# A change to a kernel

A Trainium2 kernel in Tile. Each change is traced through the code before it is run; then its result is given, and at the end why.

## The inputs

From the reference program:

~~~python
kernel_name = 'mk_hybrid_d1_jaxref_r8_52dbc0'
~~~

The reference program's inputs, by name, type and shape:

~~~text
L0_attn_a_x: float32 [4, 1024, 128]
L0_attn_a_Wq: float32 [128, 128]
L0_attn_a_Wk: float32 [128, 128]
L0_attn_a_Wv: float32 [128, 128]
L0_attn_a_Wo: float32 [128, 128]
L0_attn_b_ln_g: float32 [128]
L0_attn_b_ln_b: float32 [128]
L0_attn_b_W_in: float32 [128, 512]
L0_attn_b_conv_w: float32 [256, 4]
L0_attn_b_conv_b: float32 [256]
L0_attn_b_W_xp: float32 [256, 40]
L0_attn_b_W_dt: float32 [8, 256]
L0_attn_b_b_dt: float32 [256]
L0_attn_b_A_log: float32 [256, 16]
L0_attn_b_D_param: float32 [256]
L0_attn_b_W_out: float32 [256, 128]
L0_attn_b_res_scale: float32 [1]
L0_ffn_k0: bool [256, 512]
L0_ffn_k1: bool [512, 512]
L0_ffn_k2: bool [512, 128]
L0_ffn_s0: float32 []
L0_ffn_s1: float32 []
L0_ffn_s2: float32 []
~~~

## The kernel

This version passes the check below. Parts that the changes do not touch are left out, as marked.

~~~python
from contextlib import ExitStack, contextmanager
from itertools import chain
import concourse.bass as bass
import concourse.tile as tile
from concourse import bass_utils, mybir
from concourse._compat import with_exitstack
F32 = mybir.dt.float32
BF16 = mybir.dt.bfloat16
I32 = mybir.dt.int32
U8 = mybir.dt.uint8
F32R = mybir.dt.float32r
AF = mybir.ActivationFunctionType
ALU = mybir.AluOpType
AX = mybir.AxisListType
PSUM = bass.MemoryType.PSUM
P = 128
B, T, C = 4, 1024, 128
NP = B // 2
R = 64
NT = T // R
H, HD = 16, 8
W = 32
# ... lines 23 to 25 left out
FF = 512
E, N, DC, DR = 256, 16, 4, 8
NH = E // P
CH = 512
@with_exitstack
def hybrid_kernel(ctx: ExitStack, tc: tile.TileContext, x, Wq, Wk, Wv, Wo, ln_g, ln_b, W_in, conv_w,
# ... lines 32 to 34 left out
    class InOrder:
        def __init__(self, engine):
            self.engine = engine
# ... lines 38 to 42 left out
    ve, te, sc, gp = (InOrder(e) for e in (nc.vector, nc.tensor, nc.scalar, nc.gpsimd))
    const = ctx.enter_context(tc.tile_pool(name="const", bufs=1))
    xpool = ctx.enter_context(tc.tile_pool(name="xpool", bufs=1))
    small = ctx.enter_context(tc.tile_pool(name="small", bufs=4))
    dram = ctx.enter_context(tc.tile_pool(name="dram", bufs=1, space=bass.MemoryType.DRAM))
    pools = []
    def bank(name):
        return pools[-1].tile([P, CH], F32, tag="ps", name=name)
    @contextmanager
    def banks(n):
        with tc.tile_pool(name=f"psum{len(pools)}", bufs=n, space=PSUM) as pool:
            pools.append(pool)
            yield
            pools.pop()
    xs = []
    for bp in range(NP):
# ... lines 59 to 61 left out
        for bp in range(NP):
# ... lines 63 to 69 left out
    ident = const.tile([P, P], F32, name="ident")
# ... lines 71 to 73 left out
    spread = const.tile([P, N, P], BF16, name="spread")
    def tables():
        with tc.tile_pool(name="setup", bufs=1) as setup:
# ... lines 77 to 104 left out
    def ln_stats(src, name):
        st = small.tile([P, 4, 6], F32, tag="st", name=f"st_{name}")
        mv = small.tile([P, 4, 2], F32, tag="mv", name=f"mv_{name}")
        for i in range(4):
            ve.bn_stats(st[:, i, :], src[:, i, :])
            ve.bn_aggr(mv[:, i, :], st[:, i, :])
        rs = small.tile([P, 4], F32, tag="rs", name=f"rs_{name}")
        gp.tensor_scalar_add(rs, mv[:, :, 1:2].rearrange("p m o -> p (m o)"), EPS)
        gp.tensor_tensor(rs, rs, minus_half, ALU.pow)
        return mv, rs
    def ln_apply(dst, src, stats, name):
        mv, rs = stats
        nm = small.tile([P, 4], F32, tag="nm", name=f"nm_{name}")
        ve.scalar_tensor_tensor(nm, mv[:, :, 0:1].rearrange("p m o -> p (m o)"), -1.0, rs, ALU.mult, ALU.mult)
        for i in range(4):
            sc.activation(dst[:, i, :], src[:, i, :], AF.Identity, bias=nm[:, i : i + 1], scale=rs[:, i : i + 1])
    def attention(actx):
        wp = actx.enter_context(tc.tile_pool(name="attw", bufs=1))
        ap2 = actx.enter_context(tc.tile_pool(name="att2", bufs=2))
# ... lines 124 to 126 left out
        tiles = [(bp, m) for bp in range(NP) for m in range(NT)]
# ... lines 128 to 144 left out
        def weights_in():
            wt = spare("wt")
            for i in range(4):
                te.transpose(wt[:, i * C : (i + 1) * C], wsrc[i], ident)
            sc.copy(wqkv.rearrange("p i c -> p (i c)"), wt[:, : 3 * C])
            sc.copy(woT, wt[:, 3 * C :])
        rs = wp.tile([P, NP, NT], F32, name="rs_a")
        nm = wp.tile([P, NP, NT], F32, name="nm_a")
        def stats(bp, c):
            ms = slice(4 * c, 4 * c + 4)
            st = small.tile([P, 4, 6], F32, tag="sta", name=f"sta{bp}_{c}", bufs=2)
            mv = small.tile([P, 4, 2], F32, tag="mva", name=f"mva{bp}_{c}", bufs=2)
            for i in range(4):
                ve.bn_stats(st[:, i, :], xs[bp][:, 4 * c + i, :])
                ve.bn_aggr(mv[:, i, :], st[:, i, :])
            sd = small.tile([P, 4], F32, tag="sda", name=f"sda{bp}_{c}", bufs=2)
            sc.activation(sd, mv[:, :, 1:2].rearrange("p m o -> p (m o)"), AF.Sqrt, bias=eps_t)
            ve.reciprocal(rs[:, bp, ms], sd)
            ve.scalar_tensor_tensor(
                nm[:, bp, ms], mv[:, :, 0:1].rearrange("p m o -> p (m o)"), -1.0, rs[:, bp, ms], ALU.mult, ALU.mult
            )
        kv = [ap2.tile([P, NT, 2 * C], F32, name=f"kv{bp}", tag="kv") for bp in range(NP)]
        vS = [ap2.tile([P, C, NT], F32, name=f"vS{bp}", tag="vS") for bp in range(NP)]
        prep = {}
        def prep_steps(cc):
            bp, c = divmod(cc, NT // 4)
            xn = ap2.tile([P, 4, C], F32, name=f"xn{cc}", tag="xn")
            for i in range(4):
                m = 4 * c + i
                sc.activation(
                    xn[:, i, :], xs[bp][:, m, :], AF.Identity, bias=nm[:, bp, m : m + 1], scale=rs[:, bp, m : m + 1]
                )
            tp = spare(f"tp{cc}")
            for i in range(4):
                te.transpose(tp[:, i * P : (i + 1) * P], xn[:, i, :], ident)
            yield
            xnT = ap2.tile([P, CH], F32, name=f"xnT{cc}", tag="xnT")
            sc.copy(xnT, tp)
            pq, pk = spare(f"pq{cc}"), spare(f"pk{cc}")
            te.matmul(pq, wqkv[:, 0, :], xnT, start=True, stop=True)
            te.matmul(pk, wqkv[:, 1, :], xnT, start=True, stop=True)
            def project(i):
                pn = spare(f"pn{cc}_{i}")
                te.matmul(
                    pn[:, : 3 * C], xnT[:, i * P : (i + 1) * P], wqkv.rearrange("p i c -> p (i c)"),
# ... lines 190 to 192 left out
            qs = ap2.tile([P, 4, C], F32, name=f"qs{cc}", tag="qs")
            def keep_rows(i, pn):
                m = 4 * c + i
                sc.copy(qs[:, i], pn[:, :C])
                sc.copy(kv[bp][:, m], pn[:, C : 3 * C])
                sc.copy(vS[bp][:, :, m], pn[:, 2 * C : 3 * C])
            yield
            qT = ap3.tile([P, CH], F32, name=f"qT{cc}", tag="qT")
            sc.copy(qT, pq)
            kT = ap2.tile([P, CH], F32, name=f"kT{cc}", tag="kT")
            sc.copy(kT, pk)
            kx = kxs[cc % 2]
            for h in range(H):
                rows = slice(h * HD, (h + 1) * HD)
                nc.sync.dma_start(kx[rows, :, h % HB, :], kT[rows, :].rearrange("p (t x) -> p t x", t=4))
            for i0 in (0, 2):
                pn = project(i0), project(i0 + 1)
                yield
                keep_rows(i0, pn[0])
                keep_rows(i0 + 1, pn[1])
            vd = dram.tile([4, P, C], F32, name=f"vd{cc}")
            nc.sync.dma_start(vd.rearrange("t p c -> p t c"), kv[bp][:, 4 * c : 4 * c + 4, C:])
            vr = ap2.tile([P, 16, C], F32, name=f"vr{cc}", tag="vr")
# ... lines 216 to 220 left out
        S, E, rdens, win, prods, prodv, ew, psum, outs = ({} for _ in range(9))
        def scores(i):
            bp, m = tiles[i]
            qT, kx, _, _ = prep[i // 4]
# ... lines 225 to 227 left out
            for g in range(4):
                rows = slice(g * W, (g + 1) * W)
                for hf in range(2):
                    ch = slice(hf * 64, hf * 64 + 64)
                    heads = slice(hf * HB, (hf + 1) * HB)
                    q = qT[ch, q0 + g * W : q0 + (g + 1) * W]
                    te.matmul(
                        ps[rows, heads, 0, :], q, kx[ch, i % 4, :, g * W : (g + 1) * W], start=True, stop=True
                    )
                    if g % 2:
                        before = kx[ch, i % 4, :, (g - 1) * W : g * W]
                    elif m:
                        before = before_tile[ch, :, (g + 1) * W : (g + 2) * W]
                    else:
                        continue
                    te.matmul(ps[rows, heads, 1, :], q, before, start=True, stop=True)
            S[i] = ap2.tile([P, H, W + NT], F32, name=f"S{i}", tag="S")
            sc.copy(S[i][:, :, :W], ps[:, :, 0, :])
        def product(i):
            bp, m = tiles[i]
            if m:
                prods[i] = ap3.tile([P, NT - 1, C], F32, name=f"prod{i}", tag="prod")
                gp.tensor_tensor(
                    prods[i][:, :m], kv[bp][:, :m, :C],
                    prep[i // 4][2][:, i % 4 : i % 4 + 1, :].to_broadcast([P, m, C]), ALU.mult,
                )
        def softmax_scores(i):
            bp, m = tiles[i]
            n = W + m
            ps, s = psum.pop(("s", i)), S[i]
            if m:
                ve.copy_predicated(
                    s[:, :, :W], prev_mask.unsqueeze(1).to_broadcast([P, H, W]), ps[:, :, 1, :]
                )
                ve.tensor_reduce(
                    s[:, :, W:n].rearrange("p h m -> p m h"),
                    prods.pop(i)[:, :m].rearrange("p m (h d) -> p m h d", h=H), AX.X, ALU.add,
                )
            else:
                for g in range(4):
                    rows = slice(g * W, (g + 1) * W)
                    data = ps[rows, :, 1, :] if g % 2 else neg[rows].unsqueeze(2).to_broadcast([W, H, W])
                    ve.copy_predicated(
                        s[rows, :, :W], prev_mask[rows].unsqueeze(1).to_broadcast([W, H, W]), data
# ... lines 272 to 274 left out
            ve.tensor_tensor(s[:, :, :n], s[:, :, :n], mx.unsqueeze(2).to_broadcast([P, H, n]), ALU.subtract)
        def softmax_exp(i):
            n = W + tiles[i][1]
            E[i] = ap2.tile([P, H, W + NT], F32, name=f"E{i}", tag="E")
            sc.activation(E[i][:, :, :n], S.pop(i)[:, :, :n], AF.Exp, scale=SCALE)
        def softmax_sum(i):
            bp, m = tiles[i]
            n = W + m
            den = small.tile([P, H], F32, name=f"den{i}", tag="den")
            ve.tensor_reduce(den, E[i][:, :, :n], AX.X, ALU.add)
            rdens[i] = small.tile([P, H], F32, name=f"rden{i}", tag="rden")
            ve.reciprocal(rdens[i], den)
        def normalise(i):
            bp, m = tiles[i]
            n = W + m
            rden = rdens.pop(i)
            win[i] = ap2.tile([P, H, W], F32, name=f"ew{i}", tag="ew")
            gp.tensor_tensor(win[i], E[i][:, :, :W], rden.unsqueeze(2).to_broadcast([P, H, W]), ALU.mult)
            if m:
                er = E[i][:, :, W:n]
                gp.tensor_tensor(er, er, rden.unsqueeze(2).to_broadcast([P, H, m]), ALU.mult)
                prodv[i] = ap3.tile([P, C, NT - 1], F32, name=f"prodv{i}", tag="prod")
                gp.tensor_tensor(
                    prodv[i][:, :, :m].rearrange("p (h d) m -> p h d m", h=H),
                    vS[bp][:, :, :m].rearrange("p (h d) m -> p h d m", h=H),
                    er.unsqueeze(2).to_broadcast([P, H, HD, m]), ALU.mult,
                )
            del E[i]
        def weights(i):
            pt = spare(f"pt{i}")
            e = win.pop(i).rearrange("p h k -> p (h k)")
            for j in range(4):
                te.transpose(pt[:, j * P : (j + 1) * P], e[:, j * P : (j + 1) * P], ident)
            pt3 = pt.rearrange("p (a q) -> p a q", q=W)
            eo = ap2.tile([P, 16, W], F32, name=f"eo{i}", tag="eo")
            ve.tensor_tensor(eo, pt3, own_t.unsqueeze(1).to_broadcast([P, 16, W]), ALU.mult)
            ep = ap2.tile([P, 16, W], F32, name=f"ep{i}", tag="ep")
            if long(i):
                ve.tensor_tensor(ep, pt3, prev_t.unsqueeze(1).to_broadcast([P, 16, W]), ALU.mult)
            else:
                sc.copy(ep.rearrange("p a q -> p (a q)"), pt)
            ew[i] = eo, ep
        def long(i):
            return tiles[i][1] >= NT // 2
        def weights_before(i):
            if not long(i):
                eo, ep = ew[i]
                gp.tensor_sub(ep, ep, eo)
        def strided(i):
            bp, m = tiles[i]
            if m:
                outs[i] = ap2.tile([P, C], F32, name=f"or{i}", tag="or")
                ve.tensor_reduce(outs[i], prodv.pop(i)[:, :, :m], AX.X, ALU.add)
        def spread_values(i):
            vr = prep[i // 4][3]
            for a in range(4):
                rows = slice(a * W, (a + 1) * W)
                src = vr[rows, i % 4 * 4 : i % 4 * 4 + 4].rearrange("k g (j a d) -> k (g j) a d", j=4, d=HD)
                dst = vbs[i % 4][rows].rearrange("k g (j a d) -> k (g j) a d", j=4, d=HD)
                sc.copy(dst[:, :, a], src[:, :, a])
        def values(i):
            bp, m = tiles[i]
            eo, ep = (t.rearrange("p (j g) q -> p j g q", g=4) for t in ew.pop(i))
            vb, before = vbs[i % 4], vbs[(i - 1) % 4]
            pa = spare(f"pa{i}").rearrange("p (g j q) -> p g j q", g=4, j=4)
            for g in range(4):
                te.matmul(pa[:, g], vb[:, g], eo[:, :, g], start=g == 0, stop=False, skip_group_check=True)
            for g in range(4):
                if g % 2 or m:
                    te.matmul(
                        pa[:, g], vb[:, g - 1] if g % 2 else before[:, g + 1], ep[:, :, g],
# ... lines 346 to 348 left out
            for j in range(4):
                rows = slice(j * W, (j + 1) * W)
                sc.copy(oT[rows].rearrange("c (g q) -> c g q", g=4), pa[rows, :, j])
            orT = None
            if m:
                pot = spare(f"pot{i}")
                te.transpose(pot[:, :P], outs.pop(i), ident)
                orT = ap2.tile([P, P], F32, name=f"orT{i}", tag="orT")
                sc.copy(orT, pot[:, :P])
            outs[i] = oT, orT
        def project_out(i):
            bp, m = tiles[i]
            oT, orT = outs.pop(i)
            py = outs[i] = spare(f"py{i}")[:, :C]
            te.matmul(py, oT, woT, start=True, stop=orT is None)
            if orT is not None:
                te.matmul(py, orT, woT, start=False, stop=True)
        def residual(i):
            bp, m = tiles[i]
            ve.tensor_add(xs[bp][:, m, :], xs[bp][:, m, :], outs.pop(i))
        LEAD = 6
        preps = {}
        last = len(tiles)
        for i in range(-LEAD, last + 4):
            def at(k, stage):
                if 0 <= i + k < last:
                    stage(i + k)
            cc, step = divmod(i + LEAD, 4)
            if i < 0 and i + LEAD < NT // 4:
                for bp in range(NP):
                    stats(bp, i + LEAD)
# ... lines 380 to 386 left out
            at(-4, residual)
            at(-3, values)
            at(0, softmax_scores)
            at(1, scores)
            if step == 0 and cc < last // 4:
                preps[cc] = prep_steps(cc)
            for k in list(preps):
                next(preps[k], None)
            at(-2, spread_values)
            at(0, softmax_exp)
            at(-2, strided)
            at(-2, weights_before)
    with ExitStack() as actx:
        keep.append(True)
# ... lines 401 to 422 stand in the diff
                if w.may():
                    w.run()
    fw = ctx.enter_context(tc.tile_pool(name="ffnw", bufs=1))
    fx = ctx.enter_context(tc.tile_pool(name="ffnx", bufs=2))
    with tc.tile_pool(name="kload", bufs=1) as kl:
        k0s = kl.tile([P, 2, FF], U8, name="k0s")
        nc.gpsimd.dma_start(k0s, k0.rearrange("(i p) f -> p i f", p=P))
        k1s = kl.tile([P, 4, FF], U8, name="k1s")
        nc.gpsimd.dma_start(k1s, k1.rearrange("(i p) f -> p i f", p=P))
        k2s = kl.tile([P, 4, C], U8, name="k2s")
        nc.gpsimd.dma_start(k2s, k2.rearrange("(i p) f -> p i f", p=P))
        scal = fw.tile([P, 4], F32, name="scal")
        for i, s in enumerate((s0, s1, s2, res_scale)):
            nc.gpsimd.dma_start(scal[:, i : i + 1], s.partition_broadcast(P))
# ... lines 437 to 439 left out
        ve.tensor_single_scalar(below, scal[:, 0:2], 0.0, op=ALU.is_lt)
        ve.tensor_sub(sign, sign, below)
        total = fw.tile([P, 1], F32, name="total")
        ve.tensor_mul(below, scal[:, 0:2], sign)
        ve.tensor_scalar_mul(below, below, 2.0)
        ve.tensor_mul(total, below[:, 0:1], below[:, 1:2])
        ve.tensor_mul(total, total, scal[:, 2:3])
        twice = fw.tile([P, 2], F32, name="twice")
        ve.tensor_scalar_mul(twice, sign, 2.0)
        w0 = fw.tile([P, FF], F32R, name="w0")
        diff = kl.tile([P, FF], F32, name="diff")
        ve.tensor_sub(diff, k0s[:, 0], k0s[:, 1])
        ve.tensor_scalar_mul(w0, diff, twice[:, 0:1])
        w1 = fw.tile([P, 4, FF], F32R, name="w1")
# ... lines 454 to 538 stand in the diff
        return t
    g_t, b_t = vec("ln_g", ln_g, 1), vec("ln_b", ln_b, 1)
    cb_t, bdt_t, dp_t = vec("cb", conv_b, NH), vec("bdt", b_dt, NH), vec("dp", D_param, NH)
    w_in = mw.tile([P, 2 * E], F32, name="w_in")
    nc.sync.dma_start(w_in, W_in)
    cw = mw.tile([P, NH, DC], F32, name="cw")
    nc.gpsimd.dma_start(cw, conv_w.rearrange("(h p) k -> p h k", p=P))
    w_xp = mw.tile([P, NH, 6 * N + DR], F32, name="w_xp")
    xp = W_xp.rearrange("(h p) r -> p h r", p=P)
    for i in range(3):
        nc.gpsimd.dma_start(w_xp[:, :, 2 * N * i : 2 * N * (i + 1)], xp[:, :, DR:])
    nc.gpsimd.dma_start(w_xp[:, :, 6 * N :], xp[:, :, :DR])
    w_dt = mw.tile([6 * N + DR, E], F32, name="w_dt")
    nc.gpsimd.dma_start(w_dt[6 * N :, :], W_dt)
    a_t = mw.tile([P, NH, N], F32, name="a_t")
    nc.gpsimd.dma_start(a_t, A_log.rearrange("(h p) n -> p h n", p=P))
    sc.activation(a_t, a_t, AF.Exp)
    ve.tensor_scalar_mul(a_t, a_t, -1.0)
    w_out = mw.tile([P, NH, C], F32, name="w_out")
    nc.sync.dma_start(w_out, W_out.rearrange("(h p) c -> p h c", p=P))
    conv_d = mw.tile([P, NH, DC, P], F32, name="conv_d")
    skip_d = mw.tile([P, NH, P], F32, name="skip_d")
    for h in range(NH):
# ... lines 562 to 821 stand in the diff
        "L0_attn_b_W_out", "L0_attn_b_res_scale", "L0_ffn_k0", "L0_ffn_k1", "L0_ffn_k2",
        "L0_ffn_s0", "L0_ffn_s1", "L0_ffn_s2"]
def kernel(**inputs):
    import numpy as np
    import concourse.bacc as bacc
    nc = bacc.Bacc("TRN2", target_bir_lowering=False, num_devices=1)
    arrays, args = {}, []
    for name in _INS:
        a = np.ascontiguousarray(inputs[name])
        if a.ndim == 0:
            a = a.reshape(1)
        arrays[f"in_{name}_dram"] = a
        args.append(nc.dram_tensor(f"in_{name}_dram", a.shape, mybir.dt.from_np(a.dtype), kind="ExternalInput").ap())
    args.append(nc.dram_tensor("out_0_dram", (B, T, C), F32, kind="ExternalOutput").ap())
# ... lines 836 to 839 left out
~~~

## The check

Each version is built for the chip and then run in the instruction-level simulator with its race detector on. The run must end, and the outputs must be finite and agree with the reference within bounds. A version can fail by a data race, a semaphore race, a deadlock, NaN or inf, wrong values, a read of memory that it has not written, or a refusal by the build. The simulator fills memory that was never written with NaN and refuses most reads of bytes that still belong to an earlier tile. Tile gives a tile its slot at its first write; tiles of one tag take their slots in the order in which the code first writes them, while other ready work may be reordered; a deadlock over slots is found when the kernel is built. The race detector takes semaphore waits and drains, with what follows from them, as order. Queue order serves between TensorE's matmuls and transposes, except in the row-tile case below; on another engine it does not order a compute instruction's write after an earlier compute instruction's read, whatever the distance. It also counts as data races, when nothing orders them, two engines on one PSUM bank and 32-partition quadrant, reads included; two matmuls from different row tiles of one tiling mode into one bank and quadrant; and two Pool instructions in which different Q7 cores both read or both write the same 16 partitions, the cores being counted from each operand's start partition. A wait on an engine's compute instruction covers its earlier compute instructions. Most reads of SBUF or PSUM bytes last written under another tensor's name are refused, padding included.

## Change 1, to the kernel above

~~~diff
--- before.py
+++ after.py
@@ -401,22 +401,19 @@
         attention(actx)
         keep.clear()
     class Piece:
-        def __init__(self, banks=0, evict=False, same=False, ready=None):
-            self.banks, self.evict, self.same, self.ready = banks, evict, same, ready
-    FILL, FILL2, EVICT, NEXT, SAME = Piece(1), Piece(2), Piece(evict=True), Piece(), Piece(same=True)
+        def __init__(self, banks=0, us=0.0, evict=False, same=False, ready=None):
+            self.banks, self.us, self.evict, self.same, self.ready = banks, us, evict, same, ready
+    EVICT, NEXT, SAME = Piece(evict=True), Piece(), Piece(same=True)
+    def fill(us, banks=1):
+        return Piece(banks, us)
     class Work:
-        def __init__(self, pieces, length, first, last):
-            self.pieces, self.length, self.first, self.last = pieces, length, first, last
-            self.done, self.turn = 0, None
+        def __init__(self, pieces):
+            self.pieces = pieces
             self.next = next(pieces, None)
         def run(self):
-            if not self.next.evict:
-                self.done += 1
             self.next = next(self.pieces, None)
         def may(self):
             return self.next is not None and (self.next.ready is None or self.next.ready())
-        def due(self, i):
-            return self.done < self.length * (i + 1 - self.first) / (self.last + 1 - self.first)
     def weave(*works):
         while any(w.next for w in works):
             for w in works:
@@ -454,85 +451,82 @@
         ve.tensor_scalar(w1, k1s, twice[:, 1:2], sign[:, 1:2], ALU.mult, ALU.subtract)
         w2 = fw.tile([P, 4, C], F32R, name="w2")
         ve.tensor_scalar(w2, k2s, 2.0, -1.0, ALU.mult, ALU.add)
-    fed = {}
-    MLP_PIECES = (NT // 4) * 10
-    NORM_PIECES = (NT // 4) * 5
-    PRE_PIECES = 2 * 16
-    OUT_PIECES = NT // 4
-    def mlp(bp, tag, store, hp=None):
+    fed = set()
+    CT = NT // 4
+    HALF = CT // 2
+    def mlp(bp, c, tag, split, pool, store=False):
         xt = xs[bp]
-        parts = 1 if hp is None else 2
-        kind = F32 if hp is None else F32R
+        parts = 2 if split else 1
+        kind = F32R if split else F32
         def wt(w):
-            return w.bitcast(F32) if hp is None else w
+            return w if split else w.bitcast(F32)
         def evict(dst, src, relu):
             if relu:
                 sc.activation(dst[:, 0], src, AF.Relu)
             else:
                 sc.copy(dst[:, 0], src)
-            if hp is not None:
+            if split:
                 high = dst[:, 0].bitcast(F32)
                 if relu:
                     ve.scalar_tensor_tensor(dst[:, 1], src, 0.0, high, ALU.max, ALU.subtract)
                 else:
                     ve.tensor_sub(dst[:, 1], src, high)
-        for c in range(NT // 4):
-            u = f"{tag}{bp}_{c}"
-            tiles = xt[:, 4 * c : 4 * c + 4, :]
-            yield NEXT
-            stats = ln_stats(tiles, f"f{u}")
-            yield NEXT
-            xn = fx.tile([P, 4, C], F32, name=f"fxn{u}", tag="fxn")
-            ln_apply(xn, tiles, stats, f"f{u}")
-            yield FILL
-            tp = bank(f"ftp{u}")
+        u = f"{tag}{bp}_{c}"
+        tiles = xt[:, 4 * c : 4 * c + 4, :]
+        yield NEXT
+        stats = ln_stats(tiles, f"f{u}")
+        yield NEXT
+        xn = fx.tile([P, 4, C], F32, name=f"fxn{u}", tag="fxn")
+        ln_apply(xn, tiles, stats, f"f{u}")
+        yield fill(1.2)
+        tp = bank(f"ftp{u}")
+        for i in range(4):
+            te.transpose(tp[:, i * P : (i + 1) * P], xn[:, i, :], ident)
+        yield EVICT
+        xnT = pool.tile([P, 2, CH], kind, name=f"fxnT{u}", tag="fxnT")
+        evict(xnT, tp, False)
+        h1 = pool.tile([P, 4, 2, CH], kind, name=f"h1{u}", tag="h1")
+        h2 = pool.tile([P, 4, CH], F32, name=f"h2{u}", tag="h2")
+        for f0 in (0, 2):
+            yield fill(1.0 if split else 1.8, 2)
+            pf = [bank(f"pf{u}_{f0 + f}") for f in range(2)]
+            for f in range(2):
+                w = wt(w0[:, (f0 + f) * P : (f0 + f + 1) * P])
+                for s in range(parts):
+                    te.matmul(pf[f], w, xnT[:, s], start=s == 0, stop=s == parts - 1)
+            yield EVICT
+            for f in range(2):
+                evict(h1[:, f0 + f], pf[f], True)
+        for f in range(4):
+            yield fill(2.0 if split else 3.5)
+            pg = bank(f"pg{u}_{f}")
             for i in range(4):
-                te.transpose(tp[:, i * P : (i + 1) * P], xn[:, i, :], ident)
+                w = wt(w1[:, i, f * P : (f + 1) * P])
+                for s in range(parts):
+                    te.matmul(pg, w, h1[:, i, s], start=i + s == 0, stop=i == 3 and s == parts - 1)
             yield EVICT
-            xnT = (hp or f2).tile([P, parts, CH], kind, name=f"fxnT{u}", tag="fxnT")
-            evict(xnT, tp, False)
-            h1 = (hp or f1).tile([P, 4, parts, CH], kind, name=f"h1{u}", tag="h1")
-            h2 = (hp or f1).tile([P, 4, parts, CH], kind, name=f"h2{u}", tag="h2")
-            for f0 in (0, 2):
-                yield FILL2
-                pf = [bank(f"pf{u}_{f0 + f}") for f in range(2)]
-                for f in range(2):
-                    w = wt(w0[:, (f0 + f) * P : (f0 + f + 1) * P])
-                    for s in range(parts):
-                        te.matmul(pf[f], w, xnT[:, s], start=s == 0, stop=s == parts - 1)
-                yield EVICT
-                for f in range(2):
-                    evict(h1[:, f0 + f], pf[f], True)
+            sc.activation(h2[:, f], pg, AF.Relu)
+        yield fill(3.9)
+        po = bank(f"pfo{u}")
+        for i in range(4):
             for f in range(4):
-                yield FILL
-                pg = bank(f"pg{u}_{f}")
-                for i in range(4):
-                    w = wt(w1[:, i, f * P : (f + 1) * P])
-                    for s in range(parts):
-                        te.matmul(pg, w, h1[:, i, s], start=i + s == 0, stop=i == 3 and s == parts - 1)
-                yield EVICT
-                evict(h2[:, f], pg, True)
-            yield FILL
-            po = bank(f"pfo{u}")
-            for i in range(4):
-                for f in range(4):
-                    for s in range(parts):
-                        te.matmul(
-                            po[:, i * C : (i + 1) * C], h2[:, f, s, i * P : (i + 1) * P], wt(w2[:, f]),
-                            start=f + s == 0, stop=f == 3 and s == parts - 1,
-                        )
-            yield EVICT
-            xc = tiles.rearrange("p m c -> p (m c)")
-            ve.scalar_tensor_tensor(xc, po, total, xc, ALU.mult, ALU.add)
-            if store:
-                for b2 in range(2):
-                    nc.sync.dma_start(
-                        out[2 * bp + b2].rearrange("(m r) c -> r m c", r=R)[:, 4 * c : 4 * c + 4, :],
-                        xt[b2 * R : (b2 + 1) * R, 4 * c : 4 * c + 4, :],
-                    )
-            fed[tag, bp] = c + 1
+                te.matmul(
+                    po[:, i * C : (i + 1) * C], h2[:, f, i * P : (i + 1) * P], w2[:, f].bitcast(F32),
+                    start=f == 0, stop=f == 3,
+                )
+        yield EVICT
+        xc = tiles.rearrange("p m c -> p (m c)")
+        ve.scalar_tensor_tensor(xc, po, total, xc, ALU.mult, ALU.add)
+        if store:
+            for b2 in range(2):
+                nc.sync.dma_start(
+                    out[2 * bp + b2].rearrange("(m r) c -> r m c", r=R)[:, 4 * c : 4 * c + 4, :],
+                    xt[b2 * R : (b2 + 1) * R, 4 * c : 4 * c + 4, :],
+                )
+        fed.add((tag, bp, c))
     mw = ctx.enter_context(tc.tile_pool(name="mamw", bufs=1))
-    mn = ctx.enter_context(tc.tile_pool(name="mamn", bufs=1))
+    mn = ctx.enter_context(tc.tile_pool(name="mamn", bufs=2))
+    f1 = ctx.enter_context(tc.tile_pool(name="ffn1", bufs=1))
     def vec(name, src, n):
         t = mw.tile([P, n], F32, name=name)
         nc.gpsimd.dma_start(t, src.rearrange("(h p) -> p h", p=P))
@@ -562,260 +556,298 @@
         for k in range(DC):
             gp.tensor_scalar_mul(conv_d[:, h, k], ident, cw[:, h, k : k + 1])
         gp.tensor_scalar_mul(skip_d[:, h], ident, dp_t[:, h : h + 1])
-    def mamba_norm(bp):
-        xnT = mn.tile([P, 2, T], F32, name=f"mxnT{bp}", tag="mxnT")
-        mamba_in[bp] = xnT
-        for c in range(NT // 4):
-            u = f"{bp}_{c}"
-            tiles = xs[bp][:, 4 * c : 4 * c + 4, :]
-            yield Piece(ready=lambda c=c: fed.get(("a", bp), 0) > c)
-            stats = ln_stats(tiles, f"z{u}")
+    tails = [mw.tile([P, NH, DC - 1], F32, name=f"tail{b2}") for b2 in range(2)]
+    carry = [mw.tile([P, NH, N], F32, name=f"carry{b2}") for b2 in range(2)]
+    parts_in_order = [(b, f) for bp in range(NP) for f in range(2) for b in (2 * bp, 2 * bp + 1)]
+    order_of = {k: i for i, k in enumerate(parts_in_order)}
+    PAIRS = N // 2
+    units = [(b, f, h, j) for b, f in parts_in_order for h in range(NH) for j in range(PAIRS)]
+    PER = NH * PAIRS
+    mamba_in, mamba_pre, prepared = {}, {}, set()
+    now = [0]
+    def mamba_norm(bp, c):
+        u = f"{bp}_{c}"
+        f = c // HALF
+        tiles = xs[bp][:, 4 * c : 4 * c + 4, :]
+        before = order_of[2 * bp, f] - 4
+        yield Piece(
+            ready=lambda: ("a", bp, c) in fed and (before < 0 or parts_in_order[before + 1] in prepared)
+        )
+        stats = ln_stats(tiles, f"z{u}")
+        yield NEXT
+        z = fx.tile([P, 4, C], F32, name=f"z{u}", tag="z")
+        ln_apply(z, tiles, stats, f"z{u}")
+        gp.tensor_add(tiles, tiles, z)
+        yield NEXT
+        stats = ln_stats(z, f"n{u}")
+        yield NEXT
+        xn = fx.tile([P, 4, C], F32, name=f"mxn{u}", tag="fxn")
+        ln_apply(xn, z, stats, f"n{u}")
+        if c % HALF == 0:
+            mamba_in[bp, f] = mn.tile([P, 2, CH], F32, name=f"mxnT{bp}_{f}", tag="mxnT")
+        yield fill(1.2)
+        tp = bank(f"mtp{u}")
+        for i in range(4):
+            te.transpose(tp[:, i * P : (i + 1) * P], xn[:, i, :], ident)
+        yield EVICT
+        t0 = c % HALF * 4 * R
+        ve.tensor_scalar(
+            mamba_in[bp, f][:, :, t0 : t0 + 4 * R].rearrange("p b (m r) -> p m b r", r=R),
+            tp.rearrange("p (m b r) -> p m b r", b=2, r=R), g_t, b_t, ALU.mult, ALU.add,
+        )
+        fed.add(("n", bp, c))
+    def mamba_pre_half(b, f):
+        bp, b2, k = b // 2, b % 2, order_of[b, f]
+        yield Piece(
+            ready=lambda: all(("n", bp, c) in fed for c in range(f * HALF, (f + 1) * HALF))
+            and (k < 2 or now[0] >= (k - 1) * PER + 3)
+            and (k < 3 or ("o", *parts_in_order[k - 3]) in fed),
+            same=True,
+        )
+        v = f"{b}_{f}"
+        xnT = mamba_in[bp, f][:, b2, :]
+        u = m1.tile([P, NH, CH + DC - 1], F32, name=f"u{v}", tag="zu")
+        gate = m2.tile([P, NH, CH], F32, name=f"gate{v}", tag="gate", bufs=3)
+        u2 = m2.tile([P, NH, CH], F32, name=f"u2{v}", tag="u2")
+        dt = m2.tile([P, NH, CH], F32, name=f"dt{v}", tag="dt")
+        du = m2.tile([P, NH, CH], F32, name=f"du{v}", tag="du")
+        bc = m2.tile([6 * N, CH], BF16, name=f"bc{v}", tag="bc")
+        bd = dram.tile([N, CH], F32, name=f"bd{v}")
+        dtl = m1.tile([6 * N + DR, CH], F32, name=f"dtl{v}", tag="dtl")
+        mamba_pre[b, f] = gate, u2, dt, du, bc, bd
+        if f:
+            gp.tensor_copy(u[:, :, : DC - 1], tails[b2])
+        else:
+            gp.memset(u[:, :, : DC - 1], 0.0)
+        yield fill(1.8, 2)
+        pu = [bank(f"pu{v}_{h}") for h in range(NH)]
+        for h in range(NH):
+            te.matmul(pu[h], w_in[:, h * P : (h + 1) * P], xnT, start=True, stop=True)
+        yield EVICT
+        for h in range(NH):
+            sc.copy(u[:, h, DC - 1 :], pu[h])
+        if f == 0:
+            gp.tensor_copy(tails[b2], u[:, :, CH:])
+        yield fill(1.8, 2)
+        pz = [bank(f"pz{v}_{h}") for h in range(NH)]
+        for h in range(NH):
+            te.matmul(pz[h], w_in[:, E + h * P : E + (h + 1) * P], xnT, start=True, stop=True)
+        yield EVICT
+        for h in range(NH):
+            sc.activation(gate[:, h], pz[h], AF.Silu)
+        for h in range(NH):
+            yield fill(3.5)
+            pc = bank(f"pc{v}_{h}")
+            for k in range(DC):
+                te.matmul(pc, conv_d[:, h, k], u[:, h, k : k + CH], start=k == 0, stop=k == DC - 1)
+            yield EVICT
+            sc.activation(u2[:, h], pc, AF.Silu, bias=cb_t[:, h : h + 1])
+        yield fill(1.8)
+        px = bank(f"px{v}")
+        for h in range(NH):
+            te.matmul(px[: 6 * N + DR], w_xp[:, h], u2[:, h], start=h == 0, stop=h == NH - 1)
+        yield EVICT
+        sc.copy(bc, px[: 6 * N])
+        sc.copy(dtl[6 * N :], px[6 * N : 6 * N + DR])
+        sc.copy(dtl[:N], px[:N])
+        nc.sync.dma_start(bd, dtl[:N])
+        res = m1.tile([P, CH], F32, name=f"res{v}", tag="res")
+        ve.tensor_sub(res[: 4 * N], px[: 4 * N], bc[: 4 * N])
+        yield SAME
+        ve.tensor_copy(bc[: 4 * N], res[: 4 * N])
+        ve.tensor_sub(res[: 2 * N], res[: 2 * N], bc[: 2 * N])
+        ve.tensor_copy(bc[: 2 * N], res[: 2 * N])
+        yield fill(1.8, 2)
+        pd = [bank(f"pd{v}_{h}") for h in range(NH)]
+        for h in range(NH):
+            te.matmul(pd[h], w_dt[6 * N :, h * P : (h + 1) * P], dtl[6 * N :], start=True, stop=True)
+        yield EVICT
+        e = m1.tile([P, NH, CH], F32, name=f"e{v}", tag="e")
+        for h in range(NH):
+            sc.activation(e[:, h], pd[h], AF.Abs, bias=bdt_t[:, h : h + 1])
+            ve.tensor_scalar(dt[:, h], pd[h], bdt_t[:, h : h + 1], 0.0, ALU.add, ALU.max)
+        sc.activation(e, e, AF.Exp, scale=-1.0)
+        yield NEXT
+        w = m1.tile([P, NH, CH], F32, name=f"w{v}", tag="w")
+        ve.tensor_scalar_add(w, e, 1.0)
+        flat = [t.rearrange("p h t -> p (h t)") for t in (e, w)]
+        ve.scalar_tensor_tensor(flat[0], flat[1], 1.0, flat[0], ALU.subtract, ALU.subtract)
+        yield NEXT
+        sc.activation(w, w, AF.Ln)
+        for h in range(NH):
             yield NEXT
-            z = fx.tile([P, 4, C], F32, name=f"z{u}", tag="z")
-            ln_apply(z, tiles, stats, f"z{u}")
-            gp.tensor_add(tiles, tiles, z)
+            gp.tensor_sub(w[:, h], w[:, h], e[:, h])
+            gp.tensor_add(dt[:, h], dt[:, h], w[:, h])
             yield NEXT
-            stats = ln_stats(z, f"n{u}")
-            yield NEXT
-            xn = fx.tile([P, 4, C], F32, name=f"mxn{u}", tag="fxn")
-            ln_apply(xn, z, stats, f"n{u}")
-            yield FILL
-            tp = bank(f"mtp{u}")
+            gp.tensor_mul(du[:, h], dt[:, h], u2[:, h])
+        prepared.add((b, f))
+    def mamba_out(b, f):
+        yield Piece(ready=lambda: ("g", b, f) in fed, same=True)
+        xt, gate = xs[b // 2], mamba_pre[b, f][0]
+        rows = slice((b % 2) * R, (b % 2 + 1) * R)
+        for q in range(HALF):
+            yield fill(2.2)
+            po = bank(f"pmo{b}_{f}{q}")
             for i in range(4):
-                te.transpose(tp[:, i * P : (i + 1) * P], xn[:, i, :], ident)
-            yield EVICT
-            ve.tensor_scalar(
-                xnT[:, :, c * 4 * R : (c + 1) * 4 * R].rearrange("p b (m r) -> p m b r", r=R),
-                tp.rearrange("p (m b r) -> p m b r", b=2, r=R), g_t, b_t, ALU.mult, ALU.add,
-            )
-            fed["n", bp] = c + 1
-    chunks = [slice(c * CH, (c + 1) * CH) for c in range(T // CH)]
-    mamba_in, mamba_pre, prepared = {}, {}, set()
-    def mamba_pre_batch(b):
-        yield Piece(ready=lambda: fed.get(("n", b // 2), 0) >= NT // 8, same=True)
-        xnT = mamba_in[b // 2][:, b % 2, :]
-        u = m1.tile([P, NH, T + DC - 1], F32, name=f"u{b}", tag="zu")
-        gate = m2.tile([P, NH, T], F32, name=f"gate{b}", tag="gate")
-        u2 = [m2.tile([P, T], F32, name=f"u2{b}_{h}", tag="u2", bufs=3) for h in range(NH)]
-        dt = m2.tile([P, NH, T], F32, name=f"dt{b}", tag="dt")
-        du = m2.tile([P, NH, T], F32, name=f"du{b}", tag="du")
-        bc = m2.tile([6 * N, T], BF16, name=f"bc{b}", tag="bc")
-        bd = dram.tile([N, T], F32, name=f"bd{b}")
-        dtl = m1.tile([6 * N + DR, T], F32, name=f"dtl{b}", tag="dtl")
-        mamba_pre[b] = gate, u2, dt, du, bc, bd
-        gp.memset(u[:, :, : DC - 1], 0.0)
-        for c, cols in enumerate(chunks):
-            yield Piece(2, ready=lambda c=c: fed.get(("n", b // 2), 0) >= (c + 1) * NT // 8)
-            pu = [bank(f"pu{b}_{h}{c}") for h in range(NH)]
-            for h in range(NH):
-                te.matmul(pu[h], w_in[:, h * P : (h + 1) * P], xnT[:, cols], start=True, stop=True)
-            yield EVICT
-            for h in range(NH):
-                sc.copy(u[:, h, DC - 1 + c * CH : DC - 1 + (c + 1) * CH], pu[h])
-            yield FILL2
-            pz = [bank(f"pz{b}_{h}{c}") for h in range(NH)]
-            for h in range(NH):
-                te.matmul(pz[h], w_in[:, E + h * P : E + (h + 1) * P], xnT[:, cols], start=True, stop=True)
-            yield EVICT
-            for h in range(NH):
-                sc.activation(gate[:, h, cols], pz[h], AF.Silu)
-            for h in range(NH):
-                yield FILL
-                pc = bank(f"pc{b}_{h}{c}")
-                for k in range(DC):
-                    te.matmul(
-                        pc, conv_d[:, h, k], u[:, h, k + c * CH : k + (c + 1) * CH], start=k == 0, stop=k == DC - 1
-                    )
-                yield EVICT
-                sc.activation(u2[h][:, cols], pc, AF.Silu, bias=cb_t[:, h : h + 1])
-            yield FILL
-            px = bank(f"px{b}_{c}")
-            for h in range(NH):
-                te.matmul(px[: 6 * N + DR], w_xp[:, h], u2[h][:, cols], start=h == 0, stop=h == NH - 1)
-            yield EVICT
-            sc.copy(bc[:, cols], px[: 6 * N])
-            sc.copy(dtl[6 * N :, cols], px[6 * N : 6 * N + DR])
-            sc.copy(dtl[:N, cols], px[:N])
-            nc.sync.dma_start(bd[:, cols], dtl[:N, cols])
-            res = m1.tile([P, CH], F32, name=f"res{b}_{c}", tag="res")
-            ve.tensor_sub(res[: 4 * N], px[: 4 * N], bc[: 4 * N, cols])
-            yield SAME
-            ve.tensor_copy(bc[: 4 * N, cols], res[: 4 * N])
-            ve.tensor_sub(res[: 2 * N], res[: 2 * N], bc[: 2 * N, cols])
-            ve.tensor_copy(bc[: 2 * N, cols], res[: 2 * N])
-            yield FILL2
-            pd = [bank(f"pd{b}_{h}{c}") for h in range(NH)]
-            for h in range(NH):
-                te.matmul(
-                    pd[h], w_dt[6 * N :, h * P : (h + 1) * P], dtl[6 * N :, cols], start=True, stop=True
-                )
-            yield EVICT
-            e = m1.tile([P, NH, CH], F32, name=f"e{b}_{c}", tag="e")
-            for h in range(NH):
-                sc.activation(e[:, h], pd[h], AF.Abs, bias=bdt_t[:, h : h + 1])
-                ve.tensor_scalar(dt[:, h, cols], pd[h], bdt_t[:, h : h + 1], 0.0, ALU.add, ALU.max)
-            sc.activation(e, e, AF.Exp, scale=-1.0)
-            yield NEXT
-            w = m1.tile([P, NH, CH], F32, name=f"w{b}_{c}", tag="w")
-            ve.tensor_scalar_add(w, e, 1.0)
-            flat = [t.rearrange("p h t -> p (h t)") for t in (e, w)]
-            ve.scalar_tensor_tensor(flat[0], flat[1], 1.0, flat[0], ALU.subtract, ALU.subtract)
-            yield NEXT
-            sc.activation(w, w, AF.Ln)
-            for h in range(NH):
-                yield NEXT
-                gp.tensor_sub(w[:, h], w[:, h], e[:, h])
-                gp.tensor_add(dt[:, h, cols], dt[:, h, cols], w[:, h])
-                yield NEXT
-                gp.tensor_mul(du[:, h, cols], dt[:, h, cols], u2[h][:, cols])
-        prepared.add(b)
-    def mamba_out(b):
-        xt, gate = xs[b // 2], mamba_pre[b][0]
-        rows = slice((b % 2) * R, (b % 2 + 1) * R)
-        for q in range(NT // 4):
-            yield FILL
-            po = bank(f"pmo{b}_{q}")
-            for i in range(4):
-                m = 4 * q + i
+                t0 = (4 * q + i) * R
                 for h in range(NH):
                     te.matmul(
-                        po[rows, i * C : (i + 1) * C], gate[:, h, m * R : (m + 1) * R], w_out[:, h],
+                        po[rows, i * C : (i + 1) * C], gate[:, h, t0 : t0 + R], w_out[:, h],
                         start=h == 0, stop=h == NH - 1,
                     )
             yield EVICT
-            xc = xt[rows, 4 * q : 4 * q + 4, :].rearrange("p m c -> p (m c)")
+            c = f * HALF + q
+            xc = xt[rows, 4 * c : 4 * c + 4, :].rearrange("p m c -> p (m c)")
             ve.scalar_tensor_tensor(xc, po[rows, :], scal[rows, 3:4], xc, ALU.mult, ALU.add)
-            fed["o", b] = q + 1
-    states = [(b, h, n) for b in range(B) for h in range(NH) for n in range(N)]
-    PER = NH * N
+        fed.add(("o", b, f))
     def scans(wide, other, ready):
         bss, dbs, das, hss, pcs = {}, {}, {}, {}, {}
         py = {}
+        last = len(units) - 1
         def load_b(i):
-            if i < len(states):
-                b, _, n = states[i]
-                ready(b)
-                bss[i] = m2.tile([P, T], F32, name=f"bs{i}", tag="bs", bufs=3)
-                nc.sync.dma_start(bss[i], mamba_pre[b][5][n, :].partition_broadcast(P))
+            if i <= last:
+                b, f, _, j = units[i]
+                ready(b, f)
+                bss[i] = m2.tile([P, 2, CH], F32, name=f"bs{i}", tag="bs", bufs=3)
+                nc.sync.dma_start(bss[i], mamba_pre[b, f][5][2 * j : 2 * j + 2, :].partition_broadcast(P))
         def drive(i):
-            if i < len(states):
-                b, h, n = states[i]
-                dbs[i] = m2.tile([P, T], F32, name=f"db{i}", tag="db", bufs=3)
-                gp.tensor_tensor(dbs[i], mamba_pre[b][3][:, h], bss.pop(i), ALU.mult)
-        def decay(i):
-            if i < len(states):
-                b, h, n = states[i]
-                das[i] = wide.tile([P, T], F32, name=f"da{i}", tag="da")
-                sc.activation(das[i], mamba_pre[b][2][:, h], AF.Exp, scale=a_t[:, h, n : n + 1])
-        def pair(i):
-            if 0 <= i < len(states):
-                gp.tensor_add(hss[i + 1], hss[i + 1], hss.pop(i))
+            if i <= last:
+                b, f, h, _ = units[i]
+                dbs[i] = m2.tile([P, 2, CH], F32, name=f"db{i}", tag="db", bufs=3)
+                gp.tensor_tensor(
+                    dbs[i], mamba_pre[b, f][3][:, h].unsqueeze(1).to_broadcast([P, 2, CH]), bss.pop(i), ALU.mult
+                )
+        def decay(i, k):
+            if i <= last:
+                b, f, h, j = units[i]
+                n = 2 * j + k
+                das[i, k] = wide.tile([P, CH], F32, name=f"da{i}_{k}", tag="da", bufs=2)
+                sc.activation(das[i, k], mamba_pre[b, f][2][:, h], AF.Exp, scale=a_t[:, h, n : n + 1])
+        def fold(i):
+            if 0 <= i <= last:
+                gp.tensor_add(hss[i][:, 0], hss[i][:, 0], hss[i][:, 1])
         def total(i):
-            if i < 0:
+            if not 0 <= i <= last:
                 return
-            b, h, n = states[i]
-            if n == 1:
-                py[b, h] = wide.tile([P, T], F32, name=f"pys{b}_{h}", tag="pys")
-                for cols in chunks:
-                    te.matmul(py[b, h][:, cols], skip_d[:, h], mamba_pre[b][1][h][:, cols], start=True, stop=False)
-            hs = hss.pop(i)
-            for cols in chunks:
-                te.matmul(py[b, h][:, cols], ident, hs[:, cols], start=False, stop=n == N - 1)
+            b, f, h, j = units[i]
+            if j == 0:
+                py[b, f, h] = wide.tile([P, CH], F32, name=f"pys{b}_{f}{h}", tag="pys")
+                te.matmul(py[b, f, h], skip_d[:, h], mamba_pre[b, f][1][:, h], start=True, stop=False)
+            te.matmul(py[b, f, h], ident, hss.pop(i)[:, 0], start=False, stop=j == PAIRS - 1)
         def gated(i):
-            if i >= 0 and states[i][2] == N - 1:
-                b, h, _ = states[i]
-                gate = mamba_pre[b][0]
-                ve.tensor_mul(gate[:, h], gate[:, h], py.pop((b, h)))
+            if not 0 <= i <= last:
+                return
+            b, f, h, j = units[i]
+            if j == PAIRS - 1:
+                gate = mamba_pre[b, f][0]
+                ve.tensor_mul(gate[:, h], gate[:, h], py.pop((b, f, h)))
+                if h == NH - 1:
+                    fed.add(("g", b, f))
         for i in range(3):
             load_b(i)
         for i in range(2):
             drive(i)
-        decay(0)
-        for i, (b, h, n) in enumerate(states):
+        for k in range(2):
+            decay(0, k)
+        for i, (b, f, h, j) in enumerate(units):
+            now[0] = i
             load_b(i + 3)
             drive(i + 2)
-            if n % 2 == 0:
-                pair(i - 2)
-            hss[i] = m2.tile([P, T], F32, name=f"hs{i}", tag="hs", bufs=4)
-            ve.tensor_tensor_scan(hss[i], das.pop(i), dbs.pop(i), 0.0, ALU.mult, ALU.add)
-            pc = wide.tile([P, T], F32, name=f"pcc{i}", tag="pcc")
-            for cols in chunks:
-                te.matmul(pc[:, cols], spread[: 6 * N, n, :], mamba_pre[b][4][:, cols], start=True, stop=True)
-            if n % 2:
-                total(i - 2)
-            other(i, False)
-            decay(i + 1)
-            ve.tensor_tensor(hss[i], hss[i], pc, ALU.mult)
-            gated(i - 2)
-            other(i, True)
-        pair(len(states) - 2)
-        total(len(states) - 1)
-        gated(len(states) - 1)
+            fold(i - 1)
+            hs = hss[i] = m2.tile([P, 2, CH], F32, name=f"hs{i}", tag="hs", bufs=4)
+            db = dbs.pop(i)
+            for k in range(2):
+                n = 2 * j + k
+                first = carry[b % 2][:, h, n : n + 1] if f else 0.0
+                ve.tensor_tensor_scan(hs[:, k], das.pop((i, k)), db[:, k], first, ALU.mult, ALU.add)
+            if f == 0:
+                ve.tensor_copy(carry[b % 2][:, h, 2 * j : 2 * j + 2].unsqueeze(2), hs[:, :, CH - 1 :])
+            pc = wide.tile([P, 2, CH], F32, name=f"pcc{i}", tag="pcc")
+            for k in range(2):
+                te.matmul(
+                    pc[:, k], spread[: 6 * N, 2 * j + k, :], mamba_pre[b, f][4], start=True, stop=True
+                )
+            evictions()
+            for k in range(2):
+                decay(i + 1, k)
+            pieces(0.5)
+            ve.tensor_tensor(hs, hs, pc, ALU.mult)
+            gated(i - 3)
+            total(i - 2)
+            evictions()
+            pieces(0.5)
+        fold(last)
+        for i in (last - 1, last):
+            gated(i - 1)
+            total(i)
+        gated(last)
+    SPARE = 3
+    RATE = 3.0
     works = []
+    owed = [0.0]
     def evictions():
         for w in works:
             while w.next is not None and w.next.evict:
                 w.run()
-    def pieces(i, paced=True):
-        banks_left = 2
+    def pieces(share, forced=False):
+        owed[0] = min(owed[0] + share * RATE, RATE)
+        left = SPARE
         for w in works:
             moved = False
-            while w.may() and not w.next.evict and w.next.banks <= banks_left and not (paced and not w.due(i)):
-                if moved and not w.next.same:
+            while w.may() and not w.next.evict and w.next.banks <= left:
+                if (moved and not w.next.same) or (w.next.us and owed[0] <= 0 and not forced):
                     break
-                banks_left -= w.next.banks
+                left -= w.next.banks
+                owed[0] -= w.next.us
                 w.run()
                 moved = True
-        works[:] = [w for w in works if w.next is not None]
-    def ready(b):
-        while b not in prepared:
+    def ready(b, f):
+        while (b, f) not in prepared:
             evictions()
-            pieces(0, paced=False)
-    def other(i, late):
-        if not late:
-            evictions()
-            return
-        b, h, n = states[i]
-        if h == 0 and n == 1 and b:
-            works.insert(0, Work(mamba_out(b - 1), OUT_PIECES, i, i + 3))
-            if b == 2:
-                works.extend([
-                    Work(mamba_pre_batch(3), PRE_PIECES, i, 3 * PER - 6),
-                    Work(late_mlp(), MLP_PIECES, i + 4, 4 * PER - 2),
-                ])
-        pieces(i)
-    def late_mlp():
-        yield Piece(ready=lambda: fed.get(("o", 1), 0) == NT // 4, same=True)
-        yield from mlp(0, "b", True)
-    with banks(8), tc.tile_pool(name="half", bufs=2) as hp:
-        first = Work(mlp(0, "a", False, hp), 0, 0, 0)
-        norm = Work(mamba_norm(0), 0, 0, 0)
-        weave(first, norm)
+            pieces(0.0, forced=True)
+    def stream(*kinds):
+        for k in kinds:
+            yield from k
+    def late(bp, c, split, pool=f1):
+        f = c // HALF
+        yield Piece(ready=lambda: all(("o", b, f) in fed for b in (2 * bp, 2 * bp + 1)), same=True)
+        yield from mlp(bp, c, "b", split, pool, True)
     work = ExitStack()
     m1 = work.enter_context(tc.tile_pool(name="mam1", bufs=1))
     m2 = work.enter_context(tc.tile_pool(name="mam2", bufs=2))
-    f1 = work.enter_context(tc.tile_pool(name="ffn1", bufs=1))
-    f2 = work.enter_context(tc.tile_pool(name="ffn2", bufs=2))
+    first_half = range(HALF)
+    second_half = range(HALF, CT)
     with banks(8):
-        weave(Work(mamba_pre_batch(0), 0, 0, 0))
-    with banks(2), tc.tile_pool(name="wide", bufs=1, space=PSUM) as wide:
+        weave(
+            Work(stream(*(mlp(0, c, "a", True, f1) for c in first_half))),
+            Work(stream(*(mamba_norm(0, c) for c in first_half))),
+            Work(mamba_pre_half(*parts_in_order[0])),
+        )
+    with banks(SPARE), tc.tile_pool(name="wide", bufs=1, space=PSUM) as wide:
         keep.append(True)
         works.extend([
-            Work(mamba_pre_batch(1), PRE_PIECES, 0, PER - 6),
-            Work(mlp(1, "a", False), MLP_PIECES, 0, PER + 12),
-            Work(mamba_norm(1), NORM_PIECES, -1, 0),
-            Work(mamba_pre_batch(2), PRE_PIECES, PER - 2, 2 * PER - 5),
+            Work(stream(*(mamba_pre_half(*k) for k in parts_in_order[1:]))),
+            Work(stream(*(mamba_norm(0, c) for c in second_half), *(mamba_norm(1, c) for c in range(CT)))),
+            Work(stream(*(mamba_out(*k) for k in parts_in_order[:-1]))),
+            Work(stream(
+                *(mlp(0, c, "a", True, f1) for c in second_half),
+                *(mlp(1, c, "a", False, f1) for c in first_half),
+                *(late(0, c, False) for c in first_half),
+                *(mlp(1, c, "a", False, f1) for c in second_half),
+                *(late(0, c, False) for c in second_half),
+                *(late(1, c, True) for c in first_half),
+            )),
         ])
-        scans(wide, other, ready)
-        while works:
+        scans(wide, None, ready)
+        while any(w.next for w in works):
             evictions()
-            pieces(0, paced=False)
+            pieces(0.0, forced=True)
         keep.clear()
     with banks(8):
-        weave(Work(mamba_out(B - 1), 0, 0, 0))
-    work.close()
-    with banks(8), tc.tile_pool(name="half", bufs=2) as hp:
-        weave(Work(mlp(1, "b", True, hp), 0, 0, 0))
+        weave(Work(mamba_out(*parts_in_order[-1])))
+        work.close()
+        with tc.tile_pool(name="ffn_last", bufs=HALF) as pool:
+            weave(*(Work(late(1, c, True, pool)) for c in second_half))
 _INS = ["L0_attn_a_x", "L0_attn_a_Wq", "L0_attn_a_Wk", "L0_attn_a_Wv", "L0_attn_a_Wo",
         "L0_attn_b_ln_g", "L0_attn_b_ln_b", "L0_attn_b_W_in", "L0_attn_b_conv_w", "L0_attn_b_conv_b",
         "L0_attn_b_W_xp", "L0_attn_b_W_dt", "L0_attn_b_b_dt", "L0_attn_b_A_log", "L0_attn_b_D_param",
~~~

### Trace

1. Diff, in order.
- Piece/Work: pieces gain `us`; `due`, `done`, `length` go.
- `mlp` handles one chunk `c`: tags fxnT [P,2,CH], h1 [P,4,2,CH], h2 [P,4,CH] in `pool`; `fed` becomes a set.
- `mn` gets bufs=2; `f1` moves up; `f2` goes.
- New `tails` and `carry`, [P,2,3] and [P,2,16] each.
- `mamba_norm(bp, c)` fills mxnT [P,2,512] per half.
- `mamba_pre_half` and `mamba_out` work per (b, f); gate has 3 slots, u2/dt/du/bc 2.
- `scans`: a unit is two states over 512 steps; da moves to two one-bank tiles, pcc is two banks, pys one.
- Scheduler: `SPARE = 3`, four streams; the tail closes `work` inside `banks(8)`.

2. PSUM in the scan phase. A [P,512] F32 tile is 2048 bytes, one bank. `banks(SPARE)` takes 3, da 2, pys 1, pcc 2: exactly 8. The two `pc[:, k]` matmuls each fill one bank, as the one-bank limit in the Trainium skill's PSUM page wants. A sum of exactly 16384 bytes per partition fits.

3. Spare banks. Can a fourth be asked for while three are unread? `pieces` starts with `left = SPARE`, and `w.next.banks <= left` guards each fill. After every fill the next piece is EVICT, which stops the inner loop. In the unit loop both `pieces(0.5)` calls follow `evictions()`, as do the calls in `ready` and the drain loop. px is the one bank to examine past an eviction: after `yield SAME` only res and bc are used, so px is finished.

4. da, db, bs rotation. Start: load 0,1,2; drive 0,1; decay (0,0),(0,1). Trip 0: load 3 reuses bs 0, whose reader `drive(0)` stands earlier; drive 2 fills the third db slot; scans use da(0,0),(0,1); then decay(1,k) takes their slots. Trip 50: load 53 follows drive 50, drive 52 follows scan 49. Trip 127: load, drive and decay return by `if i <= last`. No slot needs a reader emitted later.

5. hs, fold, total, gated. Unit 7 (h=0, j=7): scan and product on trip 7, fold on trip 8, total on trip 9 with stop=True, gated on trip 10. Unit 8 has j=0: its total, which first writes the next pys, is on trip 10 after `gated(i - 3)`. So the single pys slot is read before it is rewritten. hs has 4 slots and at most units i-2, i-1, i are live. Trip 127 runs gated(124), total(125); afterwards fold(127), gated(125), total(126), gated(126), total(127), gated(127). Every unit is folded, summed and gated once.

6. Are the sums right? Product covers both halves of hs, fold adds `hs[:, 1]` into `hs[:, 0]`, total multiplies by ident. The skip term uses `mamba_pre[b, f][1][:, h]`, which is u2. Eight accumulations of pairs give 16 states.

7. Carry. Order is (0,0),(1,0),(0,1),(1,1),(2,0)... For f=0 the copy of `hs[:, :, CH - 1 :]` stands before `ve.tensor_tensor(hs, hs, pc, ...)`, so raw states are kept. Shapes are [P,2,1] on both sides. For f=1 `first` is a [P,1] of carry[b%2], all written 32 units earlier. Batch 2 rewrites carry[0] only after batch 0's second half. The scan's PSUM tensor input is only da; db and carry are in SBUF at partition 0, which agrees with the VectorE limit of one PSUM tensor.

8. Convolution tail. u has 515 columns; `u[:, :, CH:]` is the last three, saved by f=0 and copied to the head by f=1. `u[:, h, k : k + CH]` ends at 515 for k=3. b=0 f=1 is prepared third and b=2 f=0 fifth, so tails[0] is not overwritten early. All columns have a writer.

9. Reuse of u2/dt/du/bc. Part k takes the slots of part k-2, whose units end at 16(k-1)-1. The gate is `now[0] >= (k - 1) * PER + 3`: for k=2, now ≥ 19. By then pcc of unit 15, decay 15, drive 15 and the skip matmul of unit 8 are all emitted. gate: part 3 takes part 0's slot, closed by `("o", *parts_in_order[k - 3]) in fed`.

10. Can `ready` spin for ever? Part k is demanded at now = 16k-3. k=1: now 13, norms of half 0 exist. k=2: now 29 ≥ 19, and norm(0,2..3) waits on mlp(0,2..3), first in its stream. k=3: now 45 ≥ 35; ("o", part 0) needs ("g", part 0), set on trip 18. k=4: norm(1,0) has before = 0 and needs part 1 prepared; mlp(1,0..1) comes next in the stream. k=6: mlp(1,2..3) stands behind late(0,0..1), which need outputs of parts 0 and 1, gated by trip 34, against now 93. k=7: part 4 gated on trip 82, demanded at 109. `forced=True` lifts the pacing. No cycle.

11. mxnT. (1,0) takes the slot of (0,0); readers are parts 0 and 1, and `parts_in_order[before + 1] in prepared` names part 1. (1,1) likewise waits for part 3. Each half's 512 columns come from two 256-column writes.

12. mlp. In the unsplit case only `[:, 0]` of xnT and h1 is written, and `parts = 1` reads only s=0, so unwritten halves stay unread. h2 is F32 with `w2[:, f].bitcast(F32)`; dtypes agree. f1 has one slot per tag, but its chunks run in one stream, each finishing its reads first. fxn has two slots for two streams with one live tile each.

13. Residual order. late(bp, c) waits for both batches' outputs of that half; mamba_norm waits for ("a", bp, c). Nothing writes a chunk of xs after its store. The broadcast of `bd[2j:2j+2, :]` is a [P,2,512] source, matching bs.

14. Space. m2: gate 12288, u2/dt/du 24576, bc 2048, bs and db 24576, hs 16384, near 78 KiB; m1 about 16 KiB, f1 28 KiB. The old full-length tiles were larger. ffn_last takes 56 KiB after m1 and m2 are closed.

15. Tail. `work.close()` now runs while the PSUM pool opened later is still open. Would pool nesting be refused? The two lie in different memories, and among SBUF pools m2, m1 are the newest. The Trainium skill does not say how pools nest; nothing printed shows a refusal. The two last works have 2 slots each and at most 4 of 8 banks.

16. Forecast: a pass. The riskiest new access is the reuse of part k-2's buffers, closed by `now[0] >= (k - 1) * PER + 3`, followed by the carried scan state, closed by the copy before the product. What doubt remains lies in the closing of `work` under an open PSUM pool.

Verdict before the run: it passes the check (chance of passing: 77 in 100).

### Result

The version passed the check.

## Why change 1 passed

A near version deadlocked:

~~~text
DeadlockException: Deadlock detected!
Tile fxnTb1_3_7978 (needed by I-7979, InstTensorCopy from kernel.py::40) is waiting for a slot of tag 'fxnT' of pool 'ffn1' (bufs=1); all of that tag's slots are held by fxnTb1_2_7973.
If the tiles on a line above must be live at the same time, raise bufs= for their tag or give some of them another tag.
  line 867, in kernel: with tile.TileContext(nc) as tc:
~~~

From that version to this one:

~~~diff
--- before.py
+++ after.py
@@ -809,10 +809,11 @@
         for k in kinds:
             yield from k
-    def late(bp, c, split):
+    def late(bp, c, split, pool=f1):
         f = c // HALF
         yield Piece(ready=lambda: all(("o", b, f) in fed for b in (2 * bp, 2 * bp + 1)), same=True)
-        yield from mlp(bp, c, "b", split, f1, bp == 1)
-    m1 = ctx.enter_context(tc.tile_pool(name="mam1", bufs=1))
-    m2 = ctx.enter_context(tc.tile_pool(name="mam2", bufs=2))
+        yield from mlp(bp, c, "b", split, pool, True)
+    work = ExitStack()
+    m1 = work.enter_context(tc.tile_pool(name="mam1", bufs=1))
+    m2 = work.enter_context(tc.tile_pool(name="mam2", bufs=2))
     first_half = range(HALF)
     second_half = range(HALF, CT)
@@ -844,8 +845,8 @@
         keep.clear()
     with banks(8):
-        weave(
-            Work(mamba_out(*parts_in_order[-1])),
-            *(Work(late(1, c, True)) for c in second_half),
-        )
+        weave(Work(mamba_out(*parts_in_order[-1])))
+        work.close()
+        with tc.tile_pool(name="ffn_last", bufs=HALF) as pool:
+            weave(*(Work(late(1, c, True, pool)) for c in second_half))
 _INS = ["L0_attn_a_x", "L0_attn_a_Wq", "L0_attn_a_Wk", "L0_attn_a_Wv", "L0_attn_a_Wo",
         "L0_attn_b_ln_g", "L0_attn_b_ln_b", "L0_attn_b_W_in", "L0_attn_b_conv_w", "L0_attn_b_conv_b",
~~~

The place closest to breaking is the tail, where chunks 2 and 3 of the last `mlp` are woven together. Each holds its own fxnT across the first and second `pf` groups (`for f0 in (0, 2)`). The passing version gives them `tc.tile_pool(name="ffn_last", bufs=HALF)`. NT = 16, CT = 4 and HALF = 2, so each tag has a slot for both chunks.

The near version passed `f1`, bufs=1, to both `late(1, c, True)` works in one `weave`. The message names it: `fxnTb1_3_7978` waits for the `fxnT` slot of `ffn1`, held by `fxnTb1_2_7973`.

Likely the cycle is this. The banks share one tag, `ps`, whose tiles take their slots in the order in which the code first writes them, and chunk 3's first `pf` matmuls come before chunk 2's second ones. The former need chunk 3's fxnT. The latter are the last readers of chunk 2's, so the slot never frees.

The deciding rule comes from the message and the code: tiles of one tag that are live together need as many slots. `work.close()` first frees m1 and m2; whether ffn_last would fit without that is not run. During the scans all mlp chunks share one stream, so one slot of `f1` is enough there.

On a chip. No chip run of this version is shown, and a pass in the simulator leaves that open.

The trace in hindsight. Step 12 with step 15 decided it: one stream on `f1`, two slots for the woven pair. Step 15 did not ask why one slot would deadlock, and step 16 named the part k-2 buffers as riskiest instead.

Step 14 is false in "The old full-length tiles were larger": bs, db and hs were [P, T] and are [P, 2, CH], 4096 bytes both times; a u2 tile also stayed at 4096 bytes, with two slots for three, and m1's res, e and w kept their size; in m1 and m2 only the tiles of gate, dt, du, bc, u and dtl shrank.

Step 15 is false in "The two last works have 2 slots each": bufs=HALF gives 2 slots per tag in all, one per work.

The result settles the doubt over `work.close()` under an open PSUM pool: the build accepts it. The InOrder body is left out.

To carry over. When a change weaves several instances of one generator that share a tile pool, check that each tag has as many slots as there are instances holding a tile across pieces, since tiles of a tag that they share (here the banks) take their slots in the order in which the code first writes them, and this can place one instance's last reader behind another's first write.
